# A change to a kernel

A Trainium2 kernel in Tile for eight cores. Each change is traced through the code before it is run; then its result is given, and at the end why.

## The inputs

From the reference program:

~~~python
kernel_name = 'mk_xattn_ffn_d1_seqx_r4_184825'
~~~

The reference program's inputs, by name, type and shape, before any split over the cores:

~~~text
x: bfloat16 [2, 512, 1024]
ctx_4096: bfloat16 [2, 1024, 1024]
L0_xattn_x1_scale: bfloat16 [1]
L0_xattn_x1_zp: bfloat16 [1]
L0_xattn_x2_scale: bfloat16 [1]
L0_xattn_x2_zp: bfloat16 [1]
L0_ffn_gate_w: bfloat16 [1025, 3]
L0_ffn_gate_b: bfloat16 [3]
L0_ffn_w1: bfloat16 [3, 1024, 1024]
L0_ffn_b1: bfloat16 [3, 1024]
L0_ffn_w2: bfloat16 [3, 1024, 1024]
L0_ffn_b2: bfloat16 [3, 1024]
~~~

## The kernel

This version passes the check below. Lines that stand in the diff are not repeated here, as marked.

~~~python
from contextlib import ExitStack
import concourse.bass as bass
import concourse.tile as tile
from concourse import mybir
from concourse.libnrt import (
    PhysicalAddress,
    get_dma_mask_from_physical,
    logical_to_physical_core_id,
)
from concourse.masks import make_identity
# ... lines 11 to 22 stand in the diff
        "ctx_4096": ("core_a", None, None),
        "L0_ffn_w1": (None, None, "hbm"),
        "L0_ffn_b1": (None, "hbm"),
        "L0_ffn_w2": (None, None, "hbm"),
# ... lines 27 to 193 stand in the diff
            for arm in tc.SwitchCoreId([POOL], n=256):
                me = arm.logical % 8
# ... lines 196 to 407 stand in the diff
~~~

## The check

Each version is built for the chip and then run in the instruction-level simulator with its race detector on. The run must end, and the outputs must be finite and agree with the reference within bounds. A version can fail by a data race, a semaphore race, a deadlock, NaN or inf, wrong values, a read of memory that it has not written, or a refusal by the build. The simulator fills memory that was never written with NaN and refuses most reads of bytes that still belong to an earlier tile. Tile gives a tile its slot at its first write; tiles of one tag take their slots in the order in which the code first writes them, while other ready work may be reordered; a deadlock over slots is found when the kernel is built.

## Change 1, to the kernel above

~~~diff
--- before.py
+++ after.py
@@ -11,12 +11,14 @@
 F32 = mybir.dt.float32
 BF = mybir.dt.bfloat16
 I16 = mybir.dt.int16
+I32 = mybir.dt.int32
 ACTF = mybir.ActivationFunctionType
 ALU = mybir.AluOpType
 AX = mybir.AxisListType
 POOL = mybir.EngineType.Pool
 EPS = 1e-5
 NV = 153
+RSQ2 = 0.7071067811865476
 def input_shard_spec():
     return {
         "x": ("core_a", ("core_b", "hbm"), None),
@@ -27,167 +29,246 @@
         "L0_ffn_b2": (None, "hbm"),
     }
 def kernel(tc, ins, outs):
+    with tc.manual_schedule():
+        _body(tc, ins, outs)
+def _body(tc, ins, outs):
     nc = tc.nc
     out = outs[0]
     x, ctx = ins["x"], ins["ctx_4096"]
     w1, b1, w2, b2 = (ins["L0_ffn_" + n] for n in ("w1", "b1", "w2", "b2"))
     gw, gb = ins["L0_ffn_gate_w"], ins["L0_ffn_gate_b"]
+    v, a, t, gp, sp = nc.vector, nc.scalar, nc.tensor, nc.gpsimd, nc.sync
     with ExitStack() as st:
         sb = st.enter_context(tc.sbuf_pool(name="sb", bufs=1))
         tmp = st.enter_context(tc.sbuf_pool(name="tmp", bufs=3))
+        pbig = st.enter_context(tc.psum_pool(name="pbig", bufs=4))
+        pl1 = st.enter_context(tc.psum_pool(name="pl1", bufs=4))
+        ptp = st.enter_context(tc.psum_pool(name="ptp", bufs=1))
+        psm = st.enter_context(tc.psum_pool(name="psm", bufs=1))
         def T(shape, dt, name):
             return sb.tile(shape, dt, name=name)
+        def c1(name):
+            return sb.tile([128, 1], F32, name=name)
         xt = T([128, 1024], BF, "xt")
-        nc.sync.dma_start(out=xt[:], in_=x[0])
-        szb = T([128, 4], BF, "szb")
+        for j in range(2):
+            sp.dma_start(out=xt[:, 512 * j : 512 * j + 512], in_=x[0][:, 512 * j : 512 * j + 512])
+        szt = [T([128, 1], BF, f"szt{i}") for i in range(4)]
         for i, n in enumerate(("x1_scale", "x1_zp", "x2_scale", "x2_zp")):
-            nc.scalar.dma_start(
-                out=szb[:, i : i + 1],
-                in_=ins["L0_xattn_" + n][:].rearrange("(o n) -> o n", o=1).broadcast_to([128, 1]),
+            q = a if i < 2 else gp
+            q.dma_start(
+                out=szt[i][:], in_=ins["L0_xattn_" + n][:].rearrange("(o n) -> o n", o=1).broadcast_to([128, 1])
             )
         cb = [T([128, 1024], BF, f"cb{k}") for k in range(8)]
         for k in range(8):
-            nc.sync.dma_start(out=cb[k][:], in_=ctx[0, 128 * k : 128 * (k + 1), :])
+            sp.dma_start(out=cb[k][:], in_=ctx[0, 128 * k : 128 * (k + 1), :])
         gwt = T([128, 8, 3], BF, "gwt")
         gwr = T([128, 3], BF, "gwr")
         gbt = T([128, 3], BF, "gbt")
         b1r = T([12, 128], BF, "b1r")
         b2r = T([1, 3, 512], BF, "b2r")
-        nc.gpsimd.dma_start(out=gwt[:], in_=gw[0:1024, :].rearrange("(k p) e -> p k e", p=128))
-        nc.gpsimd.dma_start(out=gwr[:], in_=gw[1024:1025, :].broadcast_to([128, 3]))
-        nc.gpsimd.dma_start(out=gbt[:], in_=gb[:].rearrange("(o n) -> o n", o=1).broadcast_to([128, 3]))
-        nc.gpsimd.dma_start(out=b1r[:], in_=b1[:, :].rearrange("e (t p) -> (e t) p", p=128))
-        nc.gpsimd.dma_start(out=b2r[:], in_=b2[:, :].rearrange("(o e) d -> o e d", o=1))
         w1t = [T([128, 8, 512], BF, f"w1t{e}") for e in range(3)]
-        w2t = [T([128, 8, 512], BF, f"w2t{e}") for e in range(3)]
-        for e in range(3):
-            nc.sync.dma_start(out=w1t[e][:], in_=w1[e].rearrange("(k p) f -> p k f", p=128))
-        half = nc.sync.partition_id() % 2
-        for e in range(3):
-            for s, off in ((0, half * 512), (1, (1 - half) * 512)):
-                nc.sync.dma_start(
-                    out=w2t[e][:, 4 * s : 4 * s + 4, :],
-                    in_=w2[e][bass.ds(off, 512), :].rearrange("(k p) f -> p k f", p=128),
+        w2t = [T([128, 8, 512], BF, f"w2t{e}") for e in range(2)]
+        for kk in range(2):
+            sp.dma_start(
+                out=w1t[0][:, 4 * kk : 4 * kk + 4, :],
+                in_=w1[0][512 * kk : 512 * kk + 512, :].rearrange("(k p) f -> p k f", p=128),
+            )
+        sp.dma_start(out=gwt[:], in_=gw[0:1024, :].rearrange("(k p) e -> p k e", p=128))
+        sp.dma_start(out=gwr[:], in_=gw[1024:1025, :].broadcast_to([128, 3]))
+        sp.dma_start(out=gbt[:], in_=gb[:].rearrange("(o n) -> o n", o=1).broadcast_to([128, 3]))
+        sp.dma_start(out=b1r[:], in_=b1[:, :].rearrange("e (t p) -> (e t) p", p=128))
+        sp.dma_start(out=b2r[:], in_=b2[:, :].rearrange("(o e) d -> o e d", o=1))
+        half = sp.partition_id() % 2
+        for e in range(1, 3):
+            for kk in range(4):
+                sp.dma_start(
+                    out=w1t[e][:, 2 * kk : 2 * kk + 2, :],
+                    in_=w1[e][256 * kk : 256 * kk + 256, :].rearrange("(k p) f -> p k f", p=128),
                 )
+        onesb = T([128, 256], BF, "onesb")
+        v.memset(onesb[:], 1.0)
+        epst = c1("epst")
+        v.memset(epst[:], EPS)
         ident = T([128, 128], BF, "ident")
         make_identity(nc, ident[:])
-        onesb = T([128, 128], BF, "onesb")
-        nc.gpsimd.memset(onesb[:], 1.0)
         onesf = T([128, 128], F32, "onesf")
-        nc.gpsimd.memset(onesf[:], 1.0)
+        gp.memset(onesf[:], 1.0)
         sel0 = T([128, 128], F32, "sel0")
-        nc.gpsimd.memset(sel0[:], 0.0)
-        nc.gpsimd.memset(sel0[0:1, :], 1.0)
-        vmask = T([128, 1], F32, "vmask")
-        nc.gpsimd.memset(vmask[:], 0.0)
-        nc.gpsimd.memset(vmask[0 : NV - 128, :], 1.0)
-        tmask = T([128, 1], F32, "tmask")
-        nc.vector.tensor_scalar(out=tmask[:], in0=vmask[:], scalar1=-1.0, scalar2=1.0, op0=ALU.mult, op1=ALU.add)
-        epst = T([128, 1], F32, "epst")
-        nc.gpsimd.memset(epst[:], EPS)
-        sz = T([128, 4], F32, "sz")
-        nc.vector.tensor_copy(out=sz[:], in_=szb[:])
-        s1, z1, s2, z2 = (sz[:, i : i + 1] for i in range(4))
-        inv = T([128, 4], F32, "inv")
-        nc.vector.reciprocal(out=inv[:], in_=sz[:])
-        i1, i2 = inv[:, 0:1], inv[:, 2:3]
-        s12 = T([128, 1], F32, "s12")
-        nc.vector.tensor_tensor(out=s12[:], in0=s1, in1=s2, op=ALU.mult)
-        def ln_stats(src, name):
-            bs = T([128, 2, 6], F32, name + "bs")
-            for j in range(2):
-                nc.vector.bn_stats(out=bs[:, j, :], in_=src[:, 512 * j : 512 * j + 512])
-            mv = T([128, 2], F32, name + "mv")
-            nc.vector.bn_aggr(out=mv[:], in_=bs[:])
-            sd = T([128, 1], F32, name + "sd")
-            nc.scalar.activation(out=sd[:], in_=mv[:, 1:2], func=ACTF.Sqrt, bias=epst[:], scale=1.0)
-            r = T([128, 1], F32, name + "r")
-            nc.vector.reciprocal(out=r[:], in_=sd[:])
-            return mv[:, 0:1], r
-        m1, r1 = ln_stats(xt, "l1")
-        a1 = T([128, 1], F32, "a1")
-        nc.vector.tensor_tensor(out=a1[:], in0=r1[:], in1=i1, op=ALU.mult)
-        nb1 = T([128, 1], F32, "nb1")
-        nc.vector.tensor_tensor(out=nb1[:], in0=m1, in1=a1[:], op=ALU.mult)
-        bb1 = T([128, 1], F32, "bb1")
-        nc.vector.tensor_tensor(out=bb1[:], in0=z1, in1=nb1[:], op=ALU.subtract)
+        gp.memset(sel0[:], 0.0)
+        gp.memset(sel0[0:1, :], 1.0)
+        vmask = c1("vmask")
+        gp.memset(vmask[:], 0.0)
+        gp.memset(vmask[0 : NV - 128, :], 1.0)
+        tmask = c1("tmask")
+        gp.memset(tmask[:], 1.0)
+        gp.memset(tmask[0 : NV - 128, :], 0.0)
+        def warm(n):
+            wt = pl1.tile([128, 256], F32, name="warm", tag="l1")
+            for _ in range(n):
+                t.matmul(wt[:], lhsT=onesb[:, 0:128], rhs=onesb[:], start=True, stop=True)
+        warm(20)
+        dmy = c1("dmy")
+        a.activation(out=dmy[:], in_=epst[:], func=ACTF.Sqrt)
+        bs1 = T([128, 2, 6], F32, "bs1")
+        for j in range(2):
+            v.bn_stats(out=bs1[:, j, :], in_=xt[:, 512 * j : 512 * j + 512])
+        mv1 = T([128, 2], F32, "mv1")
+        v.bn_aggr(out=mv1[:], in_=bs1[:])
+        s1, z1, s2, z2 = (szt[i][:] for i in range(4))
+        zf = T([128, 2], F32, "zf")
+        z1f, z2f = zf[:, 0:1], zf[:, 1:2]
+        ss = c1("ss")
+        v.tensor_tensor(out=ss[:], in0=s1, in1=s1, op=ALU.mult)
+        se = c1("se")
+        v.tensor_scalar(out=se[:], in0=ss[:], scalar1=EPS, scalar2=None, op0=ALU.mult)
+        sd1 = c1("sd1")
+        a.activation(out=sd1[:], in_=mv1[:, 1:2], func=ACTF.Sqrt, bias=se[:], scale=ss[:])
+        v.tensor_copy(out=z1f, in_=z1)
+        v.tensor_copy(out=z2f, in_=z2)
+        i2 = c1("i2")
+        v.reciprocal(out=i2[:], in_=s2)
+        nz1 = c1("nz1")
+        v.tensor_scalar(out=nz1[:], in0=z1f, scalar1=-1.0, scalar2=None, op0=ALU.mult)
+        a1 = c1("a1")
+        v.reciprocal(out=a1[:], in_=sd1[:])
+        o1 = c1("o1")
+        v.scalar_tensor_tensor(out=o1[:], in0=mv1[:, 0:1], scalar=a1[:], in1=z1f, op0=ALU.mult, op1=ALU.subtract)
         q1i = T([128, 1024], I16, "q1i")
         q1 = T([128, 1024], BF, "q1")
-        nc.vector.tensor_scalar(out=q1i[:], in0=xt[:], scalar1=a1[:], scalar2=bb1[:], op0=ALU.mult, op1=ALU.add)
-        nc.vector.tensor_scalar(out=q1[:], in0=q1i[:], scalar1=0.0, scalar2=255.0, op0=ALU.max, op1=ALU.min)
         q1T = T([128, 8, 128], BF, "q1T")
-        hT = T([128, 2, 8, 128], BF, "hT")
-        xres = T([128, 2, 512], F32, "xres")
-        x1 = T([128, 1024], F32, "x1")
-        h = T([128, 1024], BF, "h")
-        Sm = T([128, 4], F32, "Sm")
-        Sabs = T([128, 4, 4], F32, "Sabs")
-        Srel = T([128, 4], F32, "Srel")
+        pt = ptp.tile([128, 8, 128], BF, name="pt", tag="tp")
+        v.tensor_scalar(out=q1i[:], in0=xt[:], scalar1=a1[:], scalar2=o1[:], op0=ALU.mult, op1=ALU.subtract)
+        v.tensor_scalar(out=q1[:], in0=q1i[:], scalar1=0.0, scalar2=255.0, op0=ALU.max, op1=ALU.min)
+        for k in range(8):
+            t.transpose(pt[:, k, :], q1[:, 128 * k : 128 * k + 128], ident[:])
+        s12 = c1("s12")
+        is12 = c1("is12")
+        v.tensor_tensor(out=s12[:], in0=s1, in1=s2, op=ALU.mult)
+        v.reciprocal(out=is12[:], in_=s12[:])
+        xs = T([128, 1024], F32, "xs")
+        xh = T([128, 1024], BF, "xh")
+        xl = T([128, 1024], BF, "xl")
+        gp.tensor_scalar(out=xs[:], in0=xt[:], scalar1=is12[:], scalar2=None, op0=ALU.mult)
+        gp.tensor_copy(out=xh[:], in_=xs[:])
+        gp.tensor_tensor(out=xl[:], in0=xs[:], in1=xh[:], op=ALU.subtract)
+        qi = [None] * 8
+        q2 = [None] * 8
+        def op1(k, on_act, sl=slice(0, 1024)):
+            if qi[k] is None:
+                qi[k] = tmp.tile([128, 1024], I16, name=f"qi{k}", tag="qi", bufs=4)
+            if on_act:
+                a.activation(out=qi[k][:, sl], in_=cb[k][:, sl], func=ACTF.Identity, bias=z2f, scale=i2[:])
+            else:
+                v.tensor_scalar(out=qi[k][:, sl], in0=cb[k][:, sl], scalar1=i2[:], scalar2=z2f, op0=ALU.mult, op1=ALU.add)
+        def op2(k, sl=slice(0, 1024)):
+            if q2[k] is None:
+                q2[k] = tmp.tile([128, 1024], BF, name=f"q2{k}", tag="q2", bufs=4)
+            v.tensor_scalar(out=q2[k][:, sl], in0=qi[k][:, sl], scalar1=0.0, scalar2=255.0, op0=ALU.max, op1=ALU.min)
+        pa = [pbig.tile([128, 512], F32, name=f"pa{j}", tag="big") for j in range(2)]
+        sm = psm.tile([128, 64], F32, name="sm")
+        pA = sm[:, 0:1]
+        def mm(k):
+            t.matmul(pA, lhsT=q1T[:, k, :], rhs=onesb[:, 0:1], start=(k == 0), stop=(k == 7))
+            for j in range(2):
+                t.matmul(pa[j][:], lhsT=q1T[:, k, :], rhs=q2[k][:, 512 * j : 512 * j + 512], start=(k == 0), stop=False)
+        op1(0, False)
+        op1(1, True)
+        op2(0)
+        a.activation(out=q1T[:, 0:4, :], in_=pt[:, 0:4, :], func=ACTF.Identity, bias=nz1[:], scale=1.0)
+        v.tensor_scalar(out=q1T[:, 4:8, :], in0=pt[:, 4:8, :], scalar1=z1f, scalar2=None, op0=ALU.subtract)
+        op2(1)
+        op1(2, False)
+        op2(2)
+        op1(3, True)
+        op1(4, False)
+        op2(3)
+        op2(4)
+        op1(5, True)
+        op1(6, True)
+        op2(5)
+        H0, H1 = slice(0, 512), slice(512, 1024)
+        op2(6)
+        op1(7, False)
+        op2(7)
+        for k in range(7):
+            mm(k)
+            if k == 4:
+                for j in range(2):
+                    sl = slice(512 * j, 512 * j + 512)
+                    t.matmul(pa[j][:], lhsT=ident[:], rhs=xh[:, sl], start=False, stop=False)
+                    t.matmul(pa[j][:], lhsT=ident[:], rhs=xl[:, sl], start=False, stop=False)
+        t.matmul(pA, lhsT=q1T[:, 7, :], rhs=onesb[:, 0:1], start=False, stop=True)
+        for j in range(2):
+            t.matmul(pa[j][:], lhsT=q1T[:, 7, :], rhs=q2[7][:, 512 * j : 512 * j + 512], start=False, stop=True)
+        ptb = ptp.tile([128, 12], BF, name="ptb", tag="tp")
+        t.transpose(ptb[:], b1r[:], ident[0:12, 0:12])
+        warm(13)
+        eps2 = c1("eps2")
+        v.tensor_tensor(out=eps2[:], in0=is12[:], in1=is12[:], op=ALU.mult)
+        v.tensor_scalar(out=eps2[:], in0=eps2[:], scalar1=EPS, scalar2=None, op0=ALU.mult)
+        zz = c1("zz")
+        v.scalar_tensor_tensor(out=zz[:], in0=s12[:], scalar=-1.0, in1=z2f, op0=ALU.mult, op1=ALU.mult)
+        bs2 = T([128, 2, 6], F32, "bs2")
+        for j in range(2):
+            v.bn_stats(out=bs2[:, j, :], in_=pa[j][:])
+        mv2 = T([128, 2], F32, "mv2")
+        v.bn_aggr(out=mv2[:], in_=bs2[:])
+        sd2 = c1("sd2")
+        a.activation(out=sd2[:], in_=mv2[:, 1:2], func=ACTF.Sqrt, bias=eps2[:], scale=1.0)
         b1f = T([128, 12], F32, "b1f")
         b1s = T([128, 12], F32, "b1s")
         b1h = T([128, 12], F32, "b1h")
-        act = [T([128, 4, 256], BF, f"act{e}") for e in range(3)]
-        actp = [T([128, 4, 256], BF, f"actp{e}") for e in range(3)]
-        fin = [T([128, 8, 512], BF, f"fin{t}") for t in range(2)]
-        ot = [T([128, 512], BF, f"ot{t}") for t in range(2)]
-        with tc.psum_pool(name="ps1", bufs=1) as ps1:
-            pt = ps1.tile([128, 8, 128], BF, name="pt")
-            for k in range(8):
-                nc.tensor.transpose(pt[:, k, :], q1[:, 128 * k : 128 * k + 128], ident[:])
-            nc.vector.tensor_scalar(out=q1T[:], in0=pt[:], scalar1=z1, scalar2=None, op0=ALU.subtract)
-            pa = ps1.tile([128, 2, 512], F32, name="pa")
-            pA = ps1.tile([128, 1], F32, name="pA")
-            for k in range(8):
-                qi = tmp.tile([128, 1024], I16, name="qi", tag="qi")
-                q2 = tmp.tile([128, 1024], BF, name="q2", tag="q2")
-                if k % 2:
-                    nc.scalar.activation(out=qi[:], in_=cb[k][:], func=ACTF.Identity, bias=z2, scale=i2)
-                else:
-                    nc.vector.tensor_scalar(out=qi[:], in0=cb[k][:], scalar1=i2, scalar2=z2, op0=ALU.mult, op1=ALU.add)
-                nc.vector.tensor_scalar(out=q2[:], in0=qi[:], scalar1=0.0, scalar2=255.0, op0=ALU.max, op1=ALU.min)
-                nc.tensor.matmul(pA[:], lhsT=q1T[:, k, :], rhs=onesb[:, 0:1], start=(k == 0), stop=(k == 7))
-                for j in range(2):
-                    nc.tensor.matmul(
-                        pa[:, j, :], lhsT=q1T[:, k, :], rhs=q2[:, 512 * j : 512 * j + 512], start=(k == 0), stop=(k == 7)
-                    )
-            zz = T([128, 1], F32, "zz")
-            nc.vector.tensor_tensor(out=zz[:], in0=s12[:], in1=z2, op=ALU.mult)
-            az = T([128, 1], F32, "az")
-            nc.vector.tensor_tensor(out=az[:], in0=pA[:], in1=zz[:], op=ALU.mult)
-            xa = T([128, 1024], F32, "xa")
-            nc.vector.tensor_scalar(out=xa[:], in0=xt[:], scalar1=az[:], scalar2=None, op0=ALU.subtract)
-            for j in range(2):
-                sl = slice(512 * j, 512 * j + 512)
-                nc.vector.scalar_tensor_tensor(
-                    out=x1[:, sl], in0=pa[:, j, :], scalar=s12[:], in1=xa[:, sl], op0=ALU.mult, op1=ALU.add
-                )
-            m2, r2 = ln_stats(x1, "l2")
-            nb2 = T([128, 1], F32, "nb2")
-            nc.vector.scalar_tensor_tensor(out=nb2[:], in0=m2, scalar=-1.0, in1=r2[:], op0=ALU.mult, op1=ALU.mult)
-            nc.vector.tensor_scalar(
-                out=h[:, 0:512], in0=x1[:, 0:512], scalar1=r2[:], scalar2=nb2[:], op0=ALU.mult, op1=ALU.add
-            )
-            nc.scalar.activation(out=h[:, 512:1024], in_=x1[:, 512:1024], func=ACTF.Identity, bias=nb2[:], scale=r2[:])
-            ph = ps1.tile([128, 8, 128], BF, name="ph")
-            for k in range(8):
-                nc.tensor.transpose(ph[:, k, :], h[:, 128 * k : 128 * k + 128], ident[:])
-            nc.vector.tensor_copy(out=hT[:, 0], in_=ph[:])
-            pl = ps1.tile([128, 3], F32, name="pl")
-            for k in range(8):
-                nc.tensor.matmul(pl[:], lhsT=hT[:, 0, k, :], rhs=gwt[:, k, :], start=(k == 0), stop=(k == 7))
-            nc.vector.tensor_copy(out=Sm[:, 0:3], in_=pl[:])
-            junk = T([128, 1024], BF, "junk")
-            nc.scalar.activation(out=junk[:], in_=h[:], func=ACTF.Abs, accum_out=Sm[:, 3:4])
-            pb = ps1.tile([128, 12], BF, name="pb")
-            nc.tensor.transpose(pb[:], b1r[:], ident[0:12, 0:12])
-            nc.vector.tensor_copy(out=b1f[:], in_=pb[:])
-            nc.vector.tensor_scalar(out=b1s[:], in0=b1f[:], scalar1=0.7071067811865476, scalar2=None, op0=ALU.mult)
-            nc.vector.tensor_scalar(out=b1h[:], in0=b1f[:], scalar1=0.5, scalar2=None, op0=ALU.mult)
+        v.tensor_copy(out=b1f[:], in_=ptb[:])
+        r2 = c1("r2")
+        v.reciprocal(out=r2[:], in_=sd2[:])
+        nb2 = c1("nb2")
+        v.scalar_tensor_tensor(out=nb2[:], in0=mv2[:, 0:1], scalar=-1.0, in1=r2[:], op0=ALU.mult, op1=ALU.mult)
+        h = T([128, 1024], BF, "h")
+        hT = T([128, 2, 8, 128], BF, "hT")
+        Sm = T([128, 5], F32, "Sm")
+        Sabs = T([128, 4, 5], F32, "Sabs")
+        Srel = T([128, 5], F32, "Srel")
+        act = T([128, 3, 4, 256], BF, "act")
+        actp = T([128, 3, 4, 256], BF, "actp")
+        x1r = T([128, 1024], F32, "x1r")
+        xres = T([128, 2, 512], F32, "xres")
+        fin = [T([128, 8, 512], BF, "fin1"), [T([128, 8, 256], BF, f"fin0{c}") for c in range(2)]]
+        ph = ptp.tile([128, 8, 128], BF, name="ph", tag="tp")
+        for q in range(2):
+            dv, ac = slice(256 * q, 256 * q + 256), slice(512 + 256 * q, 768 + 256 * q)
+            v.tensor_scalar(
+                out=h[:, dv], in0=pa[0][:, dv], scalar1=r2[:], scalar2=nb2[:], op0=ALU.mult, op1=ALU.add
+            )
+            a.activation(
+                out=h[:, ac], in_=pa[1][:, 256 * q : 256 * q + 256], func=ACTF.Identity, bias=nb2[:], scale=r2[:]
+            )
+        for k in (0, 1, 4, 5, 2, 3, 6, 7):
+            t.transpose(ph[:, k, :], h[:, 128 * k : 128 * k + 128], ident[:])
+        v.tensor_copy(out=hT[:, 0, 0:4], in_=ph[:, 0:4, :])
+        a.activation(out=hT[:, 0, 4:8], in_=ph[:, 4:8, :], func=ACTF.Identity)
+        plg = sm[:, 4:7]
+        for k in range(8):
+            t.matmul(plg, lhsT=hT[:, 0, k, :], rhs=gwt[:, k, :], start=(k == 0), stop=(k == 7))
+        junk = T([128, 1024], BF, "junk")
+        junk2 = T([128, 512], BF, "junk2")
+        v.tensor_scalar(
+            out=junk2[:], in0=h[:, 0:512], scalar1=0.0, scalar2=0.0, op0=ALU.abs_max, op1=ALU.add, accum_out=Sm[:, 3:4]
+        )
+        a.activation(out=junk[:, 0:512], in_=h[:, 512:1024], func=ACTF.Abs, accum_out=Sm[:, 4:5])
+        v.tensor_copy(out=Sm[:, 0:3], in_=plg)
+        az = c1("az")
+        v.tensor_tensor(out=az[:], in0=pA, in1=zz[:], op=ALU.mult)
+        for j in range(2):
+            v.tensor_scalar(
+                out=x1r[:, 512 * j : 512 * j + 512], in0=pa[j][:], scalar1=s12[:], scalar2=az[:], op0=ALU.mult, op1=ALU.add
+            )
+        v.tensor_scalar(out=b1s[:], in0=b1f[:], scalar1=RSQ2, scalar2=None, op0=ALU.mult)
+        v.tensor_scalar(out=b1h[:], in0=b1f[:], scalar1=0.5, scalar2=None, op0=ALU.mult)
         cc = st.enter_context(
             tc.collective(
                 replica_groups=[list(range(8))],
-                shared_outs=[hT[:, 1], xres[:], Sabs[:], Srel[:], actp[0][:], actp[1][:], actp[2][:], fin[0][:], fin[1][:]],
-                sems=7,
+                shared_outs=[hT[:, 1], xres[:], Sabs[:], Srel[:], actp[:], fin[0][:], fin[1][0][:], fin[1][1][:]],
+                sems=8,
             )
         )
         def arms():
@@ -196,212 +277,231 @@
                 phys = [
                     logical_to_physical_core_id(arm.logical - me + r, arm.node_id_4, trn_type="TRN2") for r in range(8)
                 ]
-                def eng(a, b, phys=phys):
-                    return bin(get_dma_mask_from_physical(phys[a], phys[b])).count("1")
+                def eng(s, d, phys=phys):
+                    return bin(get_dma_mask_from_physical(phys[s], phys[d])).count("1")
                 def send(r, dst, src, sem, phys=phys, me=me):
-                    pa = PhysicalAddress.from_phys(phys[r])
+                    pa_ = PhysicalAddress.from_phys(phys[r])
                     cc.remote_dma(
-                        dst, src, remote_sem=sem, pid=pa.pnc, routing_id=pa.rid,
+                        dst, src, remote_sem=sem, pid=pa_.pnc, routing_id=pa_.rid,
                         dma_engine_mask=get_dma_mask_from_physical(phys[me], phys[r]),
                     )
                 yield me, send, eng
-        sem_h, sem_s, sem_a0, sem_a1, sem_a2, sem_f0, sem_f1 = cc.sems
+        sem_h, sem_s, sem_a0, sem_a1, sem_a2, sem_f1, sem_f0a, sem_f0b = cc.sems
         for me, send, eng in arms():
             peer = me ^ 1
-            send(peer, hT[:, 1], hT[:, 0], sem_h)
-            cc.wait_inc(sem_h, eng(peer, me), acquire=[hT[:, 1]])
+            for hh in range(2):
+                send(peer, hT[:, 1, 4 * hh : 4 * hh + 4], hT[:, 0, 4 * hh : 4 * hh + 4], sem_h)
+            cc.wait_inc(sem_h, 2 * eng(peer, me), acquire=[hT[:, 1]])
             grp = [me // 4 * 4 + r for r in range(4)]
             for r in grp:
                 send(r, Sabs[:, me % 4, :], Sm[:], sem_s)
             send(peer, Srel[:], Sm[:], sem_s)
             mh, yh = (me % 2) * 512, (peer % 2) * 512
-            send(me, xres[:, 0, :], x1[:, mh : mh + 512], sem_s)
-            send(peer, xres[:, 1, :], x1[:, yh : yh + 512], sem_s)
+            send(me, xres[:, 0, :], x1r[:, mh : mh + 512], sem_s)
+            send(peer, xres[:, 1, :], x1r[:, yh : yh + 512], sem_s)
             n = sum(eng(r, me) for r in grp) + 2 * eng(peer, me) + eng(me, me)
             cc.wait_inc(sem_s, n, acquire=[Sabs[:], Srel[:], xres[:]])
-        pg = st.enter_context(tc.psum_pool(name="psg", bufs=1))
-        psl1 = st.enter_context(tc.psum_pool(name="psl1", bufs=3))
-        psl2 = st.enter_context(tc.psum_pool(name="psl2", bufs=4))
+        lohi = T([128, 2], I32, "lohi")
+        lg = T([128, 3, 3], F32, "lg")
+        lraw = T([128, 3, 3], F32, "lraw")
+        fl = T([128, 2], F32, "fl")
+        g = T([128, 2, 2], F32, "g")
+        vt = T([128, 2], F32, "vt")
+        pgt = sm[:, 8:16]
+        def route_pe():
+            Sv = T([128, 4], F32, "Sv")
+            v.tensor_tensor(out=Sv[:], in0=Sabs[:, :, 3], in1=Sabs[:, :, 4], op=ALU.add)
+            t23 = c1("t23")
+            v.tensor_tensor(out=t23[:], in0=Sv[:, 2:3], in1=Sv[:, 3:4], op=ALU.add)
+            v.scalar_tensor_tensor(
+                out=vt[:, 0:1], in0=Sv[:, 1:2], scalar=vmask[:], in1=Sv[:, 0:1], op0=ALU.mult, op1=ALU.add
+            )
+            v.scalar_tensor_tensor(
+                out=vt[:, 1:2], in0=Sv[:, 1:2], scalar=tmask[:], in1=t23[:], op0=ALU.mult, op1=ALU.add
+            )
+            t.matmul(pgt[:, 2:5], lhsT=sel0[:], rhs=Sabs[:, 0, 0:3], start=True, stop=True)
+            t.matmul(pgt[:, 0:2], lhsT=onesf[:], rhs=vt[:], start=True, stop=True)
+        def route_sel():
+            v.tensor_copy(out=lraw[:, 0, :], in_=Sm[:, 0:3])
+            v.tensor_copy(out=lraw[:, 1, :], in_=Srel[:, 0:3])
+            vm = c1("vm")
+            v.tensor_scalar(
+                out=vm[:], in0=pgt[:, 0:1], scalar1=1.0 / (NV * 1024), scalar2=1e-8, op0=ALU.mult, op1=ALU.add
+            )
+            v.tensor_copy(out=lraw[:, 2, :], in_=pgt[:, 2:5])
+            rv = c1("rv")
+            v.reciprocal(out=rv[:], in_=vm[:])
+            ratio = c1("ratio")
+            v.scalar_tensor_tensor(
+                out=ratio[:], in0=pgt[:, 1:2], scalar=1.0 / ((512 - NV) * 1024), in1=rv[:], op0=ALU.mult, op1=ALU.mult
+            )
+            badd = T([128, 3], F32, "badd")
+            v.scalar_tensor_tensor(out=badd[:], in0=gwr[:], scalar=ratio[:], in1=gbt[:], op0=ALU.mult, op1=ALU.add)
+            v.tensor_tensor(out=lg[:], in0=lraw[:], in1=badd[:].unsqueeze(1).broadcast_to([128, 3, 3]), op=ALU.add)
+            m2 = T([128, 2], F32, "m2")
+            v.tensor_tensor(out=m2[:, 0:1], in0=lg[:, 2, 1:2], in1=lg[:, 2, 2:3], op=ALU.min)
+            v.tensor_tensor(out=m2[:, 1:2], in0=lg[:, 2, 0:1], in1=lg[:, 2, 1:2], op=ALU.min)
+            v.tensor_tensor(out=fl[:, 0:1], in0=lg[:, 2, 0:1], in1=m2[:, 0:1], op=ALU.is_lt)
+            v.tensor_tensor(out=fl[:, 1:2], in0=lg[:, 2, 2:3], in1=m2[:, 1:2], op=ALU.is_le)
+            v.tensor_copy(out=lohi[:, 0:1], in_=fl[:, 0:1])
+            v.tensor_scalar(out=lohi[:, 1:2], in0=fl[:, 1:2], scalar1=-1.0, scalar2=2.0, op0=ALU.mult, op1=ALU.add)
         def gates():
-            vt = T([128, 2], F32, "vt")
-            nc.vector.scalar_tensor_tensor(
-                out=vt[:, 0:1], in0=Sabs[:, 1, 3:4], scalar=vmask[:], in1=Sabs[:, 0, 3:4], op0=ALU.mult, op1=ALU.add
-            )
-            t23 = T([128, 1], F32, "t23")
-            nc.vector.tensor_tensor(out=t23[:], in0=Sabs[:, 2, 3:4], in1=Sabs[:, 3, 3:4], op=ALU.add)
-            nc.vector.scalar_tensor_tensor(
-                out=vt[:, 1:2], in0=Sabs[:, 1, 3:4], scalar=tmask[:], in1=t23[:], op0=ALU.mult, op1=ALU.add
-            )
-            pgt = pg.tile([128, 8], F32, name="pgt")
-            nc.tensor.matmul(pgt[:, 0:2], lhsT=onesf[:], rhs=vt[:], start=True, stop=True)
-            nc.tensor.matmul(pgt[:, 2:5], lhsT=sel0[:], rhs=Sabs[:, 0, 0:3], start=True, stop=True)
-            vm = T([128, 2], F32, "vm")
-            nc.vector.tensor_scalar(
-                out=vm[:, 0:1], in0=pgt[:, 0:1], scalar1=1.0 / (NV * 1024), scalar2=1e-8, op0=ALU.mult, op1=ALU.add
-            )
-            nc.vector.tensor_scalar(
-                out=vm[:, 1:2], in0=pgt[:, 1:2], scalar1=1.0 / ((512 - NV) * 1024), scalar2=None, op0=ALU.mult
-            )
-            rv = T([128, 1], F32, "rv")
-            nc.vector.reciprocal(out=rv[:], in_=vm[:, 0:1])
-            ratio = T([128, 1], F32, "ratio")
-            nc.vector.tensor_tensor(out=ratio[:], in0=rv[:], in1=vm[:, 1:2], op=ALU.mult)
-            badd = T([128, 3], F32, "badd")
-            nc.vector.scalar_tensor_tensor(
-                out=badd[:], in0=gwr[:], scalar=ratio[:], in1=gbt[:], op0=ALU.mult, op1=ALU.add
-            )
-            lg = T([128, 3, 3], F32, "lg")
-            nc.vector.tensor_tensor(out=lg[:, 0, :], in0=Sm[:, 0:3], in1=badd[:], op=ALU.add)
-            nc.vector.tensor_tensor(out=lg[:, 1, :], in0=Srel[:, 0:3], in1=badd[:], op=ALU.add)
-            nc.vector.tensor_tensor(out=lg[:, 2, :], in0=pgt[:, 2:5], in1=badd[:], op=ALU.add)
-            mx = T([128, 3], F32, "mx")
-            nc.vector.tensor_reduce(out=mx[:], in_=lg[:], axis=AX.X, op=ALU.max)
-            d = T([128, 3, 3], F32, "d")
-            nc.vector.tensor_tensor(
-                out=d[:], in0=lg[:], in1=mx[:].unsqueeze(2).broadcast_to([128, 3, 3]), op=ALU.subtract
-            )
-            sp = T([128, 3, 3], F32, "sp")
-            sn = T([128, 3, 3], F32, "sn")
-            nc.scalar.activation(out=sp[:], in_=d[:], func=ACTF.Sigmoid)
-            nc.scalar.activation(out=sn[:], in_=d[:], func=ACTF.Sigmoid, scale=-1.0)
-            rn = T([128, 3, 3], F32, "rn")
-            nc.vector.reciprocal(out=rn[:], in_=sn[:])
-            ex = T([128, 3, 3], F32, "ex")
-            nc.vector.tensor_tensor(out=ex[:], in0=sp[:], in1=rn[:], op=ALU.mult)
-            zs = T([128, 3], F32, "zs")
-            nc.vector.tensor_reduce(out=zs[:], in_=ex[:], axis=AX.X, op=ALU.add)
-            rz = T([128, 3], F32, "rz")
-            nc.vector.reciprocal(out=rz[:], in_=zs[:])
-            p = T([128, 3, 3], F32, "p")
-            nc.vector.tensor_tensor(out=p[:], in0=ex[:], in1=rz[:].unsqueeze(2).broadcast_to([128, 3, 3]), op=ALU.mult)
-            v = T([128, 2, 3], F32, "v")
-            nc.vector.tensor_copy(out=v[:, 0, :], in_=rz[:])
-            mn = T([128, 3], F32, "mn")
-            nc.vector.tensor_tensor(out=mn[:], in0=p[:, :, 0], in1=p[:, :, 1], op=ALU.min)
-            mm = T([128, 3], F32, "mm")
-            nc.vector.tensor_tensor(out=mm[:], in0=p[:, :, 0], in1=p[:, :, 1], op=ALU.max)
-            nc.vector.tensor_tensor(out=mm[:], in0=mm[:], in1=p[:, :, 2], op=ALU.min)
-            nc.vector.tensor_tensor(out=v[:, 1, :], in0=mm[:], in1=mn[:], op=ALU.max)
-            vs = T([128, 3], F32, "vs")
-            nc.vector.scalar_tensor_tensor(
-                out=vs[:], in0=v[:, 0, :], scalar=1e-8, in1=v[:, 1, :], op0=ALU.add, op1=ALU.add
-            )
-            rvs = T([128, 3], F32, "rvs")
-            nc.vector.reciprocal(out=rvs[:], in_=vs[:])
-            vn = T([128, 2, 3], F32, "vn")
-            nc.vector.tensor_tensor(
-                out=vn[:], in0=v[:], in1=rvs[:].unsqueeze(1).broadcast_to([128, 2, 3]), op=ALU.mult
-            )
-            pq = p[:, 2, :]
-            oh = T([128, 2, 3], F32, "oh")
-            pc = T([128, 3], F32, "pc")
-            nc.vector.tensor_copy(out=pc[:], in_=pq)
-            pm = T([128, 2], F32, "pm")
-            for i in range(2):
-                nc.vector.tensor_reduce(out=pm[:, i : i + 1], in_=pc[:], axis=AX.X, op=ALU.max)
-                nc.vector.tensor_scalar(
-                    out=oh[:, i, :], in0=pc[:], scalar1=pm[:, i : i + 1], scalar2=None, op0=ALU.is_equal
-                )
-                nt = T([128, 2], F32, f"nt{i}")
-                nc.vector.tensor_scalar(
-                    out=nt[:, 0:1], in0=oh[:, i, 0:1], scalar1=-1.0, scalar2=1.0, op0=ALU.mult, op1=ALU.add
-                )
-                nc.vector.tensor_tensor(out=oh[:, i, 1:2], in0=oh[:, i, 1:2], in1=nt[:, 0:1], op=ALU.mult)
-                nc.vector.tensor_tensor(out=nt[:, 1:2], in0=nt[:, 0:1], in1=oh[:, i, 1:2], op=ALU.subtract)
-                nc.vector.tensor_tensor(out=oh[:, i, 2:3], in0=oh[:, i, 2:3], in1=nt[:, 1:2], op=ALU.mult)
-                if i == 0:
-                    nc.vector.scalar_tensor_tensor(
-                        out=pc[:], in0=oh[:, 0, :], scalar=-4.0, in1=pc[:], op0=ALU.mult, op1=ALU.add
-                    )
-            g = T([128, 2, 3], F32, "g")
-            for t in range(2):
-                t0 = T([128, 3], F32, f"gt{t}")
-                nc.vector.tensor_scalar(
-                    out=t0[:], in0=oh[:, 1, :], scalar1=vn[:, 1, t : t + 1], scalar2=None, op0=ALU.mult
-                )
-                nc.vector.scalar_tensor_tensor(
-                    out=g[:, t, :], in0=oh[:, 0, :], scalar=vn[:, 0, t : t + 1], in1=t0[:], op0=ALU.mult, op1=ALU.add
-                )
-            return g
+            d = T([128, 2, 3], F32, "d")
+            mx = T([128, 2], F32, "mx")
+            v.tensor_reduce(out=mx[:], in_=lg[:, 0:2, :], axis=AX.X, op=ALU.max)
+            v.tensor_tensor(
+                out=d[:], in0=lg[:, 0:2, :], in1=mx[:].unsqueeze(2).broadcast_to([128, 2, 3]), op=ALU.subtract
+            )
+            spos = T([128, 2, 3], F32, "spos")
+            sneg = T([128, 2, 3], F32, "sneg")
+            a.activation(out=spos[:], in_=d[:], func=ACTF.Sigmoid)
+            a.activation(out=sneg[:], in_=d[:], func=ACTF.Sigmoid, scale=-1.0)
+            rn = T([128, 2, 3], F32, "rn")
+            yield
+            v.reciprocal(out=rn[:], in_=sneg[:])
+            ex = T([128, 2, 3], F32, "ex")
+            v.tensor_tensor(out=ex[:], in0=spos[:], in1=rn[:], op=ALU.mult)
+            mn = T([128, 2], F32, "mn")
+            mm_ = T([128, 2], F32, "mm")
+            v.tensor_tensor(out=mn[:], in0=ex[:, :, 0], in1=ex[:, :, 1], op=ALU.min)
+            v.tensor_tensor(out=mm_[:], in0=ex[:, :, 0], in1=ex[:, :, 1], op=ALU.max)
+            zs = T([128, 2], F32, "zs")
+            v.tensor_reduce(out=zs[:], in_=ex[:], axis=AX.X, op=ALU.add)
+            yield
+            v.tensor_tensor(out=mm_[:], in0=mm_[:], in1=ex[:, :, 2], op=ALU.min)
+            vv = T([128, 2, 2], F32, "vv")
+            v.reciprocal(out=vv[:, 0, :], in_=zs[:])
+            v.tensor_tensor(out=mm_[:], in0=mm_[:], in1=mn[:], op=ALU.max)
+            v.tensor_tensor(out=vv[:, 1, :], in0=mm_[:], in1=vv[:, 0, :], op=ALU.mult)
+            vs = T([128, 2], F32, "vs")
+            v.scalar_tensor_tensor(out=vs[:], in0=vv[:, 0, :], scalar=1e-8, in1=vv[:, 1, :], op0=ALU.add, op1=ALU.add)
+            yield
+            rvs = T([128, 2], F32, "rvs")
+            v.reciprocal(out=rvs[:], in_=vs[:])
+            v.tensor_tensor(out=vv[:], in0=vv[:], in1=rvs[:].unsqueeze(1).broadcast_to([128, 2, 2]), op=ALU.mult)
+            dl = T([128, 2], F32, "dl")
+            v.tensor_tensor(out=dl[:, 0:1], in0=lg[:, 2, 1:2], in1=lg[:, 2, 0:1], op=ALU.subtract)
+            v.tensor_tensor(out=dl[:, 1:2], in0=lg[:, 2, 1:2], in1=lg[:, 2, 2:3], op=ALU.subtract)
+            l2 = T([128, 2], F32, "l2")
+            v.scalar_tensor_tensor(
+                out=l2[:, 0:1], in0=dl[:, 0:1], scalar=fl[:, 0:1], in1=lg[:, 2, 0:1], op0=ALU.mult, op1=ALU.add
+            )
+            v.scalar_tensor_tensor(
+                out=l2[:, 1:2], in0=dl[:, 1:2], scalar=fl[:, 1:2], in1=lg[:, 2, 2:3], op0=ALU.mult, op1=ALU.add
+            )
+            yield
+            isf = c1("isf")
+            v.tensor_tensor(out=isf[:], in0=l2[:, 0:1], in1=l2[:, 1:2], op=ALU.is_ge)
+            nisf = c1("nisf")
+            v.tensor_scalar(out=nisf[:], in0=isf[:], scalar1=-1.0, scalar2=1.0, op0=ALU.mult, op1=ALU.add)
+            dv_ = T([128, 2], F32, "dv_")
+            v.tensor_tensor(out=dv_[:], in0=vv[:, 0, :], in1=vv[:, 1, :], op=ALU.subtract)
+            v.scalar_tensor_tensor(
+                out=g[:, :, 0], in0=dv_[:], scalar=isf[:], in1=vv[:, 1, :], op0=ALU.mult, op1=ALU.add
+            )
+            v.scalar_tensor_tensor(
+                out=g[:, :, 1], in0=dv_[:], scalar=nisf[:], in1=vv[:, 1, :], op0=ALU.mult, op1=ALU.add
+            )
+            yield
         def l1(e, ft, slots, ps):
             for k in range(8):
                 rhs = hT[:, slots[0], k, :] if len(slots) == 1 else hT[:, :, k, :]
                 o = ps[:, 128 * slots[0] : 128 * slots[0] + 128 * len(slots)]
                 if len(slots) == 2:
                     o = o.rearrange("p (s t) -> p s t", s=2)
-                nc.tensor.matmul(
-                    o, lhsT=w1t[e][:, k, 128 * ft : 128 * ft + 128], rhs=rhs, start=(k == 0), stop=(k == 7)
-                )
+                t.matmul(o, lhsT=w1t[e][:, k, 128 * ft : 128 * ft + 128], rhs=rhs, start=(k == 0), stop=(k == 7))
         def actf(e, ft, ps):
             c = 4 * e + ft
-            dst = act[e][:, ft, :]
+            dst = act[:, e, ft, :]
             if e == 0:
-                nc.scalar.activation(out=dst, in_=ps[:], func=ACTF.Tanh, bias=b1f[:, c : c + 1], scale=1.0)
+                a.activation(out=dst, in_=ps[:], func=ACTF.Tanh, bias=b1f[:, c : c + 1], scale=1.0)
             elif e == 1:
                 er = tmp.tile([128, 256], BF, name="er", tag="er")
                 u = tmp.tile([128, 256], BF, name="u", tag="u")
-                nc.scalar.activation(out=er[:], in_=ps[:], func=ACTF.Erf, bias=b1s[:, c : c + 1], scale=0.7071067811865476)
-                nc.vector.tensor_scalar(
-                    out=u[:], in0=ps[:], scalar1=0.5, scalar2=b1h[:, c : c + 1], op0=ALU.mult, op1=ALU.add
-                )
-                nc.vector.scalar_tensor_tensor(out=dst, in0=er[:], scalar=1.0, in1=u[:], op0=ALU.add, op1=ALU.mult)
+                a.activation(out=er[:], in_=ps[:], func=ACTF.Erf, bias=b1s[:, c : c + 1], scale=RSQ2)
+                v.tensor_scalar(out=u[:], in0=ps[:], scalar1=0.5, scalar2=b1h[:, c : c + 1], op0=ALU.mult, op1=ALU.add)
+                v.scalar_tensor_tensor(out=dst, in0=er[:], scalar=1.0, in1=u[:], op0=ALU.add, op1=ALU.mult)
             else:
                 sg = tmp.tile([128, 256], BF, name="sg", tag="er")
-                nc.scalar.activation(out=sg[:], in_=ps[:], func=ACTF.Sigmoid, bias=b1f[:, c : c + 1], scale=1.0)
-                nc.vector.scalar_tensor_tensor(
+                a.activation(out=sg[:], in_=ps[:], func=ACTF.Sigmoid, bias=b1f[:, c : c + 1], scale=1.0)
+                v.scalar_tensor_tensor(
                     out=dst, in0=ps[:], scalar=b1f[:, c : c + 1], in1=sg[:], op0=ALU.add, op1=ALU.mult
                 )
         sem_a = [sem_a0, sem_a1, sem_a2]
         def exch(e):
             for me, send, eng in arms():
                 peer = me ^ 1
-                send(peer, actp[e][:], act[e][:], sem_a[e])
-                cc.wait_inc(sem_a[e], eng(peer, me), acquire=[actp[e][:]])
-        g = None
-        for e in range(3):
+                send(peer, actp[:, e], act[:, e], sem_a[e])
+                cc.wait_inc(sem_a[e], eng(peer, me), acquire=[actp[:, e]])
+        ps0 = [pl1.tile([128, 256], F32, name="l1ps", tag="l1") for _ in range(4)]
+        for ft in range(4):
+            l1(0, ft, (0,), ps0[ft])
+        for ft in range(4):
+            l1(0, ft, (1,), ps0[ft])
+            actf(0, ft, ps0[ft])
+            if ft == 2:
+                route_pe()
+        route_sel()
+        exch(0)
+        rsp = [sp.value_load(lohi[0:1, i : i + 1], min_val=i, max_val=1 + i) for i in range(2)]
+        rpe = [t.value_load(lohi[0:1, i : i + 1], min_val=i, max_val=1 + i) for i in range(2)]
+        for s, off in ((0, half * 512), (1, (1 - half) * 512)):
+            for i in range(2):
+                for q in range(2):
+                    sp.dma_start(
+                        out=w2t[i][:, 4 * s + 2 * q : 4 * s + 2 * q + 2, :],
+                        in_=w2[bass.ds(rsp[i], 1), bass.ds(off + 256 * q, 256), :].rearrange(
+                            "o (k p) f -> p (o k) f", p=128
+                        ),
+                    )
+        gg = gates()
+        for e in (1, 2):
             for ft in range(4):
-                ps = psl1.tile([128, 256], F32, name="l1ps")
-                if e == 0:
-                    l1(e, ft, (0,), ps)
-                    l1(e, ft, (1,), ps)
-                else:
-                    l1(e, ft, (0, 1), ps)
+                ps = pl1.tile([128, 256], F32, name="l1ps", tag="l1")
+                l1(e, ft, (0, 1), ps)
                 actf(e, ft, ps)
+                next(gg, None)
             exch(e)
-            if e == 0:
-                g = gates()
-        sem_f = [sem_f0, sem_f1]
-        for t in (1, 0):
-            pp = []
-            acc = xres[:, t, :]
-            for e in range(3):
-                p2 = psl2.tile([128, 512], F32, name="p2")
-                nc.tensor.matmul(p2[:], lhsT=onesb[0:1, :], rhs=b2r[0:1, e, :], start=True, stop=False)
-                for s in range(2):
-                    buf = act[e] if s == 0 else actp[e]
-                    tt = t if s == 0 else 1 - t
-                    for ft in range(4):
-                        nc.tensor.matmul(
-                            p2[:], lhsT=buf[:, ft, 128 * tt : 128 * tt + 128], rhs=w2t[e][:, 4 * s + ft, :],
-                            start=False, stop=(s == 1 and ft == 3),
-                        )
-                if e < 2:
-                    na = tmp.tile([128, 512], F32, name="na", tag="na")
-                    dst = na[:]
-                else:
-                    dst = ot[t][:]
-                nc.vector.scalar_tensor_tensor(
-                    out=dst, in0=p2[:], scalar=g[:, t, e : e + 1], in1=acc, op0=ALU.mult, op1=ALU.add
-                )
-                acc = dst
+        def l2(ps, i, tt, cols):
+            t.matmul(ps, lhsT=onesb[0:1, 0:128], rhs=b2r[0:1, bass.ds(rpe[i], 1), cols], start=True, stop=False)
+            for s in range(2):
+                buf = act if s == 0 else actp
+                sl = tt if s == 0 else 1 - tt
+                for ft in range(4):
+                    t.matmul(
+                        ps, lhsT=buf[:, bass.ds(rpe[i], 1), ft, 128 * sl : 128 * sl + 128],
+                        rhs=w2t[i][:, 4 * s + ft, cols], start=False, stop=(s == 1 and ft == 3),
+                    )
+        def comb(dst, ps, i, tt, acc):
+            v.scalar_tensor_tensor(
+                out=dst, in0=ps, scalar=g[:, tt, i : i + 1], in1=acc, op0=ALU.mult, op1=ALU.add
+            )
+        def gather(dst, src, sem):
             for me, send, eng in arms():
-                send(0, fin[t][:, me, :], ot[t][:], sem_f[t])
+                send(0, dst[:, me, :], src, sem)
                 if me == 0:
-                    cc.wait_inc(sem_f[t], sum(eng(r, 0) for r in range(8)), acquire=[fin[t][:]])
-        pid = nc.sync.partition_id()
+                    cc.wait_inc(sem, sum(eng(r, 0) for r in range(8)), acquire=[dst[:]])
+        na = [T([128, 512], F32, f"na{i}") for i in range(2)]
+        ot = [T([128, 512], BF, f"ot{i}") for i in range(2)]
+        full = slice(0, 512)
+        for tt in (1, 0):
+            pp = [pbig.tile([128, 512], F32, name="p2", tag="big") for _ in range(2)]
+            l2(pp[0][:], 0, tt, full)
+            comb(na[tt][:], pp[0][:], 0, tt, xres[:, tt, :])
+            if tt == 1:
+                l2(pp[1][:], 1, tt, full)
+                comb(ot[tt][:], pp[1][:], 1, tt, na[tt][:])
+                gather(fin[0], ot[1][:], sem_f1)
+            else:
+                for c in range(2):
+                    cs = slice(256 * c, 256 * c + 256)
+                    l2(pp[1][:, cs], 1, tt, cs)
+                    comb(ot[tt][:, cs], pp[1][:, cs], 1, tt, na[tt][:, cs])
+                    gather(fin[1][c], ot[0][:, cs], (sem_f0a, sem_f0b)[c])
+        pid = sp.partition_id()
         with tc.If(pid == 0):
-            for t in (1, 0):
+            dst = out[:, :, :].rearrange("b (j q p) (h d) -> p h q (b j) d", q=2, p=128, h=2)
+            for f, tt, cs in ((fin[0], 1, full), (fin[1][0], 0, slice(0, 256)), (fin[1][1], 0, slice(256, 512))):
                 for hh in range(2):
-                    src = fin[t][:].rearrange("p (j q) d -> p q j d", q=2)[:, hh]
-                    dst = out[:, :, :].rearrange("b (j q p) (h d) -> p h q (b j) d", q=2, p=128, h=2)
-                    nc.sync.dma_start(out=dst[:, hh, (hh + t) % 2], in_=src)
+                    src = f[:].rearrange("p (j q) d -> p q j d", q=2)[:, hh]
+                    sp.dma_start(out=dst[:, hh, (hh + tt) % 2, :, cs], in_=src)
~~~

### Trace

1. The hunks, in order.
   - Constants: `I32` and `RSQ2`.
   - Body: wrapped in `tc.manual_schedule()`.
   - PSUM: the scoped pools become `pbig` (4), `pl1` (4), `ptp` (1) and `psm` (1), open throughout.
   - Loads: `xt` in two parts, four `szt` tiles, `w1t` in pieces, two `w2t` tiles.
   - First norm: the scale is folded into the square root.
   - Attention: tags `qi` and `q2` with 4 slots; the residual enters `pa` as `xh` plus `xl`.
   - Second norm: reads `pa` directly. `Sm` grows to 5 columns.
   - Collective: 8 semaphores, `sem_h` split in two sends, `actp` one tile, `fin` three tiles.
   - Routing: `lohi` selects two experts through registers on SP and PE.
   - Output: the last tile goes in two column halves.

2. PSUM space. `pbig` needs 4 x 2048 = 8192 bytes, `pl1` 4 x 1024 = 4096, `ptp` 8 x 128 x 2 = 2048, `psm` 64 x 4 = 256. The sum is 14592 of 16384 bytes. Do banks fit? With each pool rounded to banks the count is 4 + 2 + 1 + 1 = 8, which is exact. With each 1 KiB slot rounded up it would be 10, which does not fit. The printed lines do not show the rounding, so a build refusal remains a possible risk rather than a finding.

3. If two `l1` tiles do share a bank, does one group damage another? `l1(0, ft, (0,), ps0[ft])` runs k = 0..7 and stops before ft + 1 starts. The Trainium skill's PSUM page says that a start clears bits over the bank and leaves data, so a finished group keeps its sums. Within `ps0[0]`, slot 1 starts only after slot 0 has ended. The sums survive. ScalarE reading one half while PE writes the other would need bank ordering from the tracker, and this rests on the same layout question.

4. Attention slots. The code writes `op1`/`op2` for all eight k before the first `mm(k)`. Does `op2(4)` wait for ever on slot 0 of `q2`? On VectorE the order is op2(0), half of `q1T`, op2(1), op1(2), op2(2), op1(4), op2(3), op2(4). PE's queue goes from the transposes to `mm(0)`, which needs `q1T` and `q2[0]`. Both are produced before `op2(4)`. So `mm(0)` frees slot 0 and `op2(4)` goes on; `mm(3)` frees the slot for `op2(7)`. For `qi`, op1(4) reuses the slot that op2(0) has read, op1(5) that of op2(1), op1(7) that of op2(3), each already earlier on VectorE. With order kept per engine there is no cycle.

5. The other tags. `ptp`: `ptb` waits for both reads of `pt`; `ph` waits for `b1f`, whose copy precedes the `h` writes on VectorE. `l1`: two `warm` tiles have only PE accessors, then four `ps0` tiles, each freed by `actf`. `big`: `pa0`, `pa1`, two `p2` for tt = 1, then two for tt = 0 that take the slots of `pa`, last read by `x1r`. Every release stands ahead of its need.

6. First norm arithmetic. `sd1` = sqrt(ss*var + EPS*ss) = s1*sqrt(var + EPS), so `a1` equals the old r1/s1. `o1` = mean*a1 - z1 and `q1i` = x*a1 - o1, as before. ScalarE adds `nz1` = -z1 to `pt[:, 0:4]`, VectorE subtracts z1 from the rest. They read one bank, but one tensor, so the tracker serialises them.

7. Residual. `pa` gains x/s12 as `xh` + `xl` through `ident` at k = 4, with start False, inside the group begun at k = 0 and stopped at k = 7. `x1r` = s12*pa + pA*zz, zz = -s12*z2: the old x1. The second norm drops the row constant, which normalisation removes, and `eps2` = EPS/s12^2 matches the scaling.

8. Bank `sm` holds `pA`, `plg` and `pgt`. Can the start of `plg` destroy `pA`? `pA` has stopped by then, and only bits are cleared. `az` reads columns 0:1, `plg` wrote 4:7, `pgt` writes 8:13. No accumulation is reopened.

9. Semaphores. `sem_h` receives two sends from the peer and waits `2 * eng(peer, me)`, the total. `sem_s`: four `Sabs`, one `Srel`, one `xres` from the peer, one from itself; n is the group sum + 2 peer + 1 self. Each `sem_a` has one sender. `sem_f1`, `sem_f0a`, `sem_f0b` each take eight sends and wait on that sum. Eight names unpack `sems=8`, and every remote destination is in `shared_outs`.

10. Routing indices. `lohi[0]` = (lg0 < min(lg1, lg2)), in {0, 1}; `lohi[1]` = 2 - (lg2 <= min(lg0, lg1)), in {1, 2}. Excluding 0 gives (1, 2), excluding 1 gives (0, 2), excluding 2 gives (0, 1). The bounds `min_val=i, max_val=1 + i` hold. `w2` offsets end at 512 + 256 + 256 = 1024. `route_sel` writes `lohi` before either load of it.

11. Gates. `next(gg, None)` runs eight times against five yields, so `g` is complete before `comb`. The top value is 1/zs, the second is the median ex times 1/zs, normalised as before; `isf` gives the higher of the two to the right index. `l2` picks `act`, `actp`, `b2r` by `rpe` and `w2t[i]` by `rsp`, the same `lohi`.

12. Output. In tt = 0, c = 1 starts in the bank of c = 0 while VectorE may read c = 0; same tile, so the two are serialised and the data stays. `fin[1][c]` is [128, 8, 256] and matches `cs` in `dst`. `onesb` is written before `warm`; each new SBUF tile has a writer before its reader.

13. Weighing: no certain fault on the printed lines. The riskiest new access is the reuse of `q2` slots by `op2(4)`, closed by `mm(0)` needing only earlier work. The bank count of step 2 is the chief remaining doubt. The forecast is that the version passes.

Verdict before the run: it passes the check (chance of passing: 68 in 100).

### Result

The version was refused by the build.

~~~text
ValueError: Not enough space for pool "ptp" with 2 kb per partition, max_allocated=0 in MemoryType.PSUM. There was 0 banks left
Pool allocated at kernel.py:54
~~~

## Trying a fix

Step 2 names this as its second count: each 1 KiB `pl1` slot takes a whole bank, so `pbig` 4 plus `pl1` 4 leave "0 banks left" for `ptp`. Two banks must be freed. `ps0` keeps four `l1` tiles live, whereas `big` never needs more than two.

~~~diff
--- before.py
+++ after.py
@@ -42,5 +42,5 @@
         sb = st.enter_context(tc.sbuf_pool(name="sb", bufs=1))
         tmp = st.enter_context(tc.sbuf_pool(name="tmp", bufs=3))
-        pbig = st.enter_context(tc.psum_pool(name="pbig", bufs=4))
+        pbig = st.enter_context(tc.psum_pool(name="pbig", bufs=2))
         pl1 = st.enter_context(tc.psum_pool(name="pl1", bufs=4))
         ptp = st.enter_context(tc.psum_pool(name="ptp", bufs=1))
~~~

The bank count becomes 2 + 4 + 1 + 1 = 8. The new risk is slot order: the first `p2` pair waits for `x1r` to read `pa`, and the second pair for the two `comb` calls of tt = 1. VectorE reaches all of these before it needs the waiting matmuls, so no cycle arises. What remains is a fault that the early refusal hid, for instance in the register-indexed operands of `l2`. Chance of passing: 74 in 100.

The patched version stopped with an error in the simulator.

~~~text
concourse.bass_interp.WorkerFailure: Worker process crashed during simulation: 1 (exit code 1), 2 (exit code 1), 3 (exit code 1), 4 (exit code 1), 5 (exit code 1), 6 (exit code 1), 7 (exit code 1), 8 (exit code 1)
Worker 1 raised NotImplementedError: DVE TensorScalarPtr out=[dt.bfloat16@junk2_394_set:[[512, 128], [1, 512]], dt.float32@Sm_360_set+3:[[5, 128], [1, 1]]] in=[dt.bfloat16@h_358_set:[[1024, 128], [1, 512]], 0, 0] op0=AluOpType.abs_max reverse0=False op1=AluOpType.add reverse1=False apply_transpose=False is_tensor_scalar_addr=False is_scalar_tensor_tensor=False is_tensor_tensor_scan=False negate_second_output=False  update:S[DVE_88]++1 layer=timed_kernel: abs_max has no VectorE implementation on trn2 (neuron-cc rejects it); use GpSimd
(The other workers' errors are in this exception's `raised`, and on stderr.)
~~~

### A second try, on top of the first

The first fault is gone: the kernel now builds with `pbig` at two slots, and the run reaches an instruction that the refusal hid. All eight workers crashed; worker 1's line is the one printed. It names a VectorE TensorScalarPtr from `h` to `junk2`, 512 columns, with accumulator output at `Sm` +3 and op0 abs_max, which has no VectorE implementation on trn2. That is the `v.tensor_scalar` which change 1 added for `Sm[:, 3:4]`. Step 11 and the other steps never tested whether the engine has the operation. The repair must supply the sum of absolute values of `h[:, 0:512]`. ScalarE's `ACTF.Abs` with `accum_out` already does this for the other half, and did it for the whole row before the change, so it needs no untried operation. No other printed line uses abs_max.

~~~diff
--- before.py
+++ after.py
@@ -252,7 +252,5 @@
         junk = T([128, 1024], BF, "junk")
         junk2 = T([128, 512], BF, "junk2")
-        v.tensor_scalar(
-            out=junk2[:], in0=h[:, 0:512], scalar1=0.0, scalar2=0.0, op0=ALU.abs_max, op1=ALU.add, accum_out=Sm[:, 3:4]
-        )
+        a.activation(out=junk2[:], in_=h[:, 0:512], func=ACTF.Abs, accum_out=Sm[:, 3:4])
         a.activation(out=junk[:, 0:512], in_=h[:, 512:1024], func=ACTF.Abs, accum_out=Sm[:, 4:5])
         v.tensor_copy(out=Sm[:, 0:3], in_=plg)
~~~

Column 3 then holds the sum for the first half and column 4 the sum for the second, so `Sv` still adds to the row total. Both activations follow ScalarE's `h` and `hT` writes, and nothing ScalarE waits for there depends on `Sm`, so no cycle arises. Space is unchanged. The later half of the kernel has not yet run: the register-indexed `l2` operands, the routing and the output remain the chief risk. Chance of passing: 73 in 100.

The patched version passed the check.

The run confirms that both faults are cured: the build accepts the pools and the simulator runs to the end with right values. Nothing was run on a chip. Given up are the spare `big` slots, so the first `p2` pair waits for `x1r` and the second for the `comb` calls of tt = 1, and the VectorE share of the absolute sum. Packing two `l1` tiles into one bank would keep four `big` slots.

## Why change 1 failed

The Trainium skill's PSUM page gives a partition 8 banks of 2 KiB, and a pool slot is padded to whole banks. The byte total of 14592 therefore decided nothing: the four pools asked for 4 + 4 + 1 + 1 = 10 banks. Before the change the pools did not all stand open together: `ps1`, with 7 banks of tiles, closed before `psg`, `psl1` and `psl2` took 1 + 3 + 4 = 8.

The second fault is one of engine support: an operation in `ALU` need not exist on every engine, and the simulator's message gives the rule for this one. Before the change, ScalarE's `ACTF.Abs` took the whole sum.

On a chip. The build refuses this version, so no program exists and nothing reaches a chip.

The trace in hindsight. Step 2 went wrong in its weighing. It computed "With each 1 KiB slot rounded up it would be 10, which does not fit", the right total, then set it aside because "The printed lines do not show the rounding". The padding of a PSUM slot to a bank is a rule of the pools, so the first two pool lines had already settled the case. Its 4 + 2 + 1 + 1 assumed two 1 KiB slots in one bank. Step 13 carried the error on with "no certain fault on the printed lines".

Step 3 then examined two `l1` tiles in one bank, a layout that neither the failing nor the patched version has.

The trace also never asked whether VectorE has the operation in `op0=ALU.abs_max, op1=ALU.add, accum_out=Sm[:, 3:4]`. The build stopped at the pools, so its message said nothing of that line; the run of the first try exposed it.

To carry over. When a change opens several PSUM pools at once, count slots times whole banks against 8, since a 1 KiB tile takes a full bank; a byte total below 16 KiB proves nothing. When it moves an operation to another engine, check that the engine has it, since a refusal by the build can hide that fault.
